# A change to a kernel

A Trainium2 kernel in Tile for eight cores. Each change is traced through the code before it is run; then its result is given, and at the end why.

## The inputs

From the reference program:

~~~python
kernel_name = 'mk_cond_seq_d1_seqx_r4_af4df1'
~~~

The reference program's inputs, by name, type and shape, before any split over the cores:

~~~text
x: bfloat16 [16, 256, 256]
cond_1024: bfloat16 [16, 256]
L0_cond_ln_g: bfloat16 [256]
L0_cond_ln_b: bfloat16 [256]
L0_cond_Wg: bfloat16 [256, 256]
L0_cond_bg: bfloat16 [256]
L0_cond_Wb: bfloat16 [256, 256]
L0_cond_bb: bfloat16 [256]
L0_cond_Wqkv: bfloat16 [768, 256]
L0_cond_bqkv: bfloat16 [768]
L0_cond_Wp: bfloat16 [256, 256]
L0_cond_bp: bfloat16 [256]
L0_cond_W1: bfloat16 [1024, 256]
L0_cond_b1: bfloat16 [1024]
L0_cond_W2: bfloat16 [256, 1024]
L0_cond_b2: bfloat16 [256]
~~~

## The kernel

This version passes the check below.

~~~python
from concourse import mybir
import concourse.bass as bass
from concourse.libnrt import (
    PhysicalAddress,
    get_dma_mask_from_physical,
    logical_to_physical_core_id,
)
AF = mybir.ActivationFunctionType
OP = mybir.AluOpType
ET = mybir.EngineType
BF = mybir.dt.bfloat16
F32 = mybir.dt.float32
PSUM = bass.MemoryType.PSUM
EPS = 1e-5
SHIFT = 64.0
H, HD = 16, 16
def input_shard_spec():
    ax = ("core_a", "core_b", "hbm")
    return {"x": (ax, None, None), "cond_1024": (ax, None)}
class Plan:
    LAT = {"PE": 0.20, "DVE": 0.14, "ACT": 0.16, "POOL": 0.16, "SP": 0.0}
    def __init__(self, slots):
        self.ops, self.slots = [], slots
    def op(self, eng, dur, prio, fn, deps=(), at=0.0, acq=None, rel=()):
        o = dict(eng=eng, dur=dur, prio=prio, fn=fn, deps=[d for d in deps if d], at=at, acq=acq, rel=list(rel), n=len(self.ops))
        self.ops.append(o)
        return o
    def run(self, heat, warm_at, heat_until):
        free = {e: 9.2 for e in self.LAT}
        avail = dict(self.slots)
        pending_rel = []
        todo, order, gaps = list(self.ops), [], []
        while todo:
            best = None
            for o in todo:
                if any("end" not in d for d in o["deps"]):
                    continue
                r = o["at"]
                for d in o["deps"]:
                    same = d["eng"] == o["eng"]
                    r = max(r, d["end"] + (0.0 if same and o["eng"] in ("PE", "SP") else self.LAT[d["eng"]]))
                if o["acq"]:
                    if avail[o["acq"]] == 0:
                        rel = [t for t, g in pending_rel if g == o["acq"]]
                        if not rel:
                            continue
                        r = max(r, min(rel))
                t = max(r, free[o["eng"]])
                o["r"], o["t"] = r, t
                if best is None or (t, o["prio"], o["n"]) < (best["t"], best["prio"], best["n"]):
                    best = o
            assert best is not None, [o["prio"] for o in todo]
            o = best
            if o["acq"]:
                if avail[o["acq"]]:
                    avail[o["acq"]] -= 1
                else:
                    pending_rel.remove(min(x for x in pending_rel if x[1] == o["acq"]))
            dur = o["dur"] * (1.63 if o["eng"] == "PE" and o["t"] < warm_at else 1.0)
            gap = o["t"] - free[o["eng"]]
            if o["eng"] == "PE" and gap > 0.1 and o["t"] < heat_until:
                n = max(1, int(round((1.0 if o["t"] < 11.5 else 0.85) * gap / (0.131 if o["t"] > warm_at else 0.213))))
                order.append((free["PE"], -1, heat(n)))
            o["end"] = o["t"] + dur
            free[o["eng"]] = o["end"]
            for tag in o["rel"]:
                pending_rel.append((o["end"] + 0.15, tag))
            for x in [x for x in pending_rel if x[0] <= o["t"]]:
                pending_rel.remove(x)
                avail[x[1]] += 1
            todo.remove(o)
            order.append((o["t"], o["n"], o["fn"]))
        order.sort(key=lambda x: (x[0], x[1]))
        return order
def kernel(tc, ins, outs):
    nc = tc.nc
    with (
        tc.tile_pool(name="const", bufs=1) as cp,
        tc.tile_pool(name="work", bufs=2) as wp,
        tc.tile_pool(name="pexp", bufs=4) as ep,
        tc.tile_pool(name="ps_s", bufs=2, space=PSUM) as ps_s,
        tc.tile_pool(name="ps_o", bufs=2, space=PSUM) as ps_o,
        tc.tile_pool(name="ps_m", bufs=2, space=PSUM) as ps_m,
        tc.manual_schedule(engines={ET.PE, ET.Activation, ET.DVE, ET.Pool, ET.SP}),
    ):
        body(tc, nc, ins, outs, cp, wp, ep, ps_s, ps_o, ps_m)
def body(tc, nc, ins, outs, cp, wp, ep, ps_s, ps_o, ps_m):
    out = outs[0]
    x = ins["x"]
    W = {k[8:]: v for k, v in ins.items() if k.startswith("L0_cond_")}
    V, G, P, S = nc.vector, nc.gpsimd, nc.tensor, nc.scalar
    pl = Plan({"s": 1, "O": 2, "m": 2})
    op = pl.op
    BASE = 8.7
    def sb(shape, dt, name):
        return cp.tile(shape, dt, name=name)
    xs = [sb([128, 2, 256], BF, f"xs{b}") for b in range(2)]
    wg = sb([128, 2, 256], BF, "wg")
    wb = sb([128, 2, 256], BF, "wb")
    wqkv = [sb([128, 3, 256], BF, f"wqkv{i}") for i in range(2)]
    wpr = sb([128, 2, 256], BF, "wpr")
    cond = sb([2, 256], BF, "cond")
    rows = sb([4, 256], BF, "rows")
    bqkv = sb([1, 768], BF, "bqkv")
    bpb = sb([128, 256], BF, "bpb")
    xb = [sb([128, 2, 256], BF, f"xb{b}") for b in range(2)]
    def ld_w(t, src):
        nc.sync.dma_start(out=t[:], in_=src.rearrange("(n p) d -> p n d", p=128))
    def ld_r(eng, i, n):
        eng.dma_start(out=rows[i : i + 1, :], in_=W[n][None, :])
    nc.sync.dma_start(out=xs[0][:], in_=x[0].rearrange("(p j) d -> p j d", p=128))
    ld_w(wg, W["Wg"])
    ld_w(wb, W["Wb"])
    nc.sync.dma_start(out=cond[:], in_=ins["cond_1024"][:, :])
    ld_w(wqkv[0], W["Wqkv"][0:384])
    ld_r(nc.sync, 3, "bb")
    ld_r(nc.sync, 1, "ln_b")
    nc.sync.dma_start(out=xs[1][:], in_=x[1].rearrange("(p j) d -> p j d", p=128))
    ld_w(wqkv[1], W["Wqkv"][384:768])
    ld_w(wpr, W["Wp"])
    nc.sync.dma_start(out=bpb[:], in_=W["bp"][None, :].broadcast_to([128, 256]))
    T_X0, T_WG, T_WB, T_COND, T_WQ0, T_ROWS, T_BQ, T_X1, T_WQ1, T_WP = 11.02, 11.45, 11.84, 11.86, 12.75, 13.0, 12.4, 13.7, 14.3, 17.5
    ident = sb([128, 128], BF, "ident")
    warm = sb([128, 256], BF, "warm")
    neghalf = sb([128, 2], F32, "neghalf")
    cmat = sb([128, 2, 2, 128], BF, "cmat")
    mcol = sb([128, 1], BF, "mcol")
    ones = sb([1, 128], BF, "ones")
    bq_pad = sb([1, 16, 32], BF, "bq_pad")
    bvr = sb([1, 256], BF, "bvr")
    wqT = sb([128, 2, 16, 32], BF, "wqT")
    wkT = sb([128, 2, 16, 32], BF, "wkT")
    wvT = sb([128, 2, 256], BF, "wvT")
    vaug = [sb([128, 2, 16, 17], BF, f"vaug{b}") for b in range(2)]
    kc = sb([128, 1], F32, "kc")
    V.memset(ident[:], 0.0)
    V.memset(warm[:], 0.0)
    V.memset(neghalf[:], -0.5)
    G.affine_select(
        out=ident[:], in_=ident[:], compare_op=OP.not_equal, fill=1.0, base=0,
        pattern=[[-1, 128]], channel_multiplier=1,
    )
    ld_r(G, 0, "ln_g")
    ld_r(G, 2, "bg")
    G.dma_start(out=bqkv[:], in_=W["bqkv"][None, :])
    V.memset(cmat[:], -1.0 / 256.0)
    V.memset(mcol[:], 1.0 / 256.0)
    V.memset(bq_pad[:], 0.0)
    for t in range(2):
        V.tensor_tensor(cmat[:, t, t, :], cmat[:, t, t, :], ident[:], op=OP.add)
    V.memset(bq_pad[0:1, :, 16:17], -SHIFT)
    V.memset(ones[:], 1.0)
    for b in range(2):
        V.memset(vaug[b][:, :, :, 16:17], 1.0)
    V.tensor_reduce(kc[:], ident[:].rearrange("p (i s) -> p s i", s=32)[:, 16, :], mybir.AxisListType.X, OP.add)
    zero = warm[:].rearrange("p (h s) -> p h s", s=16)
    for t in (wqT, wkT):
        for k in range(2):
            S.copy(t[:, k, :, 16:32], zero)
    pw = ps_s.tile([128, 2, 512], F32, name="pw", tag="s")
    hot = {"dst": pw[:, 0, 0:256]}
    def heat(n):
        def go():
            d = hot["dst"]
            if d is not None:
                for _ in range(n):
                    P.matmul(d, warm[:, 0:128], warm[:, 0 : d.shape[-1]], start=True, stop=True)
        return go
    T = {}
    def pt_(key, pool, shape, dt, tag):
        T[key] = pool.tile(shape, dt, name=key, tag=tag)
        return T[key]
    st = [sb([128, 2, 6], F32, f"st1{b}") for b in range(2)]
    mv = [sb([128, 2, 2], F32, f"mv1{b}") for b in range(2)]
    rs = [sb([128, 2], F32, f"rs1{b}") for b in range(2)]
    z = [sb([128, 2, 256], BF, f"z1{b}") for b in range(2)]
    zdep = [[], []]
    def ln1(b, prio, at):
        for j in range(2):
            def f1(j=j):
                V.bn_stats(st[b][:, j, :], xs[b][:, j, :])
            def f2(j=j):
                V.bn_aggr(mv[b][:, j, :], st[b][:, j, :])
            def f3(j=j):
                V.tensor_scalar(rs[b][:, j : j + 1], mv[b][:, j, 1:2], EPS, None, op0=OP.add)
            def f4(j=j):
                G.tensor_tensor(rs[b][:, j : j + 1], rs[b][:, j : j + 1], neghalf[:, 0:1], op=OP.pow)
            on_v = True
            def f5(j=j, eng=V if on_v else G):
                eng.tensor_scalar(z[b][:, j, :], xs[b][:, j, :], mv[b][:, j, 0:1], rs[b][:, j : j + 1], op0=OP.subtract, op1=OP.mult)
            a = op("DVE", 0.335, prio + j, f1, at=at[j])
            a = op("DVE", 0.075, prio + j - 1.5, f2, [a], at=15.2 if b else 0)
            a = op("DVE", 0.07, prio + j - 1.5, f3, [a])
            a = op("POOL", 0.505, prio + j, f4, [a])
            zdep[b].append(op("DVE" if on_v else "POOL", 0.256 if on_v else 1.19, prio + j - 1.5, f5, [a]))
    ln1(0, 2, (T_X0, T_X0))
    def transposes(dst, w, blocks, k):
        for n, i in enumerate(blocks):
            P.transpose(dst[:, k, 128 * n : 128 * n + 128], w[:, i, 128 * k : 128 * k + 128], ident[:])
    def wtrans(name, w, nb, prio, at, evs):
        def f(k):
            def go():
                if k == 0:
                    pt_(name, ps_m, [128, 2, 128 * nb], BF, "m")
                transposes(T[name], w, range(nb), k)
            return go
        a = op("PE", 0.066 * nb, prio, f(0), at=at, acq="m")
        a = op("PE", 0.066 * nb, prio, f(1), [a])
        r = []
        for n, (eng, dur, fn) in enumerate(evs):
            r.append(op(eng, dur, prio + 0.1 * n, (lambda fn=fn: fn(T[name])), [a] + r[-1:], rel=["m"] if n == len(evs) - 1 else []))
        return r
    wTg, wTb = sb([128, 2, 256], BF, "wTg"), sb([128, 2, 256], BF, "wTb")
    dg = wtrans("p_wg", wg, 2, 3, T_WG, [("ACT", 0.478, lambda p: S.copy(wTg[:], p[:]))])
    db = wtrans("p_wb", wb, 2, 4, T_WB, [("ACT", 0.478, lambda p: S.copy(wTb[:], p[:]))])
    def wq_half(i, prio, at, eng):
        e, d = (S.copy, 0.264) if eng == "ACT" else (V.tensor_copy, 0.331)
        hs = slice(8 * i, 8 * i + 8)
        def pv_(p, c):
            return p[:].rearrange("p k (h d c) -> p k h d c", h=8, c=3)[:, :, :, :, c]
        return wtrans(f"p_wqkv{i}", wqkv[i], 3, prio, at, [
            (eng, d, lambda p: e(wkT[:, :, hs, 0:16], pv_(p, 1))),
            (eng, d, lambda p: e(wqT[:, :, hs, 0:16], pv_(p, 0))),
            (eng, d, lambda p: e(wvT[:, :, 128 * i : 128 * i + 128].rearrange("p k (h d) -> p k h d", h=8), pv_(p, 2))),
        ])
    condT = sb([128, 2, 2], BF, "condT")
    cols = sb([128, 2, 4], F32, "cols")
    A = sb([128, 2, 2], F32, "A")
    B = sb([128, 2, 2], F32, "B")
    g_ = sb([128, 2, 2], F32, "g_")
    b_ = sb([128, 2, 2], F32, "b_")
    def f_pc():
        pc = pt_("pc", ps_o, [128, 2, 2], BF, "O")
        for c in range(2):
            P.transpose(pc[:, c, :], cond[:, 128 * c : 128 * c + 128], ident[0:2, 0:2])
    def f_pr():
        pr = pt_("pr", ps_o, [128, 2, 4], BF, "O")
        for c in range(2):
            P.transpose(pr[:, c, :], rows[:, 128 * c : 128 * c + 128], ident[0:4, 0:4])
    def f_pgb():
        pgb = pt_("pgb", ps_o, [128, 2, 2, 2], F32, "O")
        for i, wt in enumerate((wTg, wTb)):
            for c in range(2):
                for k in range(2):
                    P.matmul(pgb[:, i, c, :], wt[:, k, 128 * c : 128 * c + 128], condT[:, k, :], start=(k == 0), stop=(k == 1))
    def col(i):
        return cols[:, :, i : i + 1].broadcast_to([128, 2, 2])
    a = op("PE", 0.06, 5, f_pc, at=T_COND, acq="O")
    dc = op("DVE", 0.067, 2, lambda: V.tensor_copy(condT[:], T["pc"][:]), [a], rel=["O"])
    a = op("PE", 0.06, 5, f_pr, at=T_ROWS, acq="O")
    dr = op("DVE", 0.067, 2, lambda: V.tensor_copy(cols[:], T["pr"][:]), [a], rel=["O"])
    dgb = op("PE", 0.22, 6, f_pgb, [dc, dg[0], db[0]], acq="O")
    d1 = op("DVE", 0.073, 5, lambda: V.tensor_tensor(g_[:], T["pgb"][:, 0, :, :], col(2), op=OP.add), [dgb, dr])
    d2 = op("DVE", 0.073, 5.5, lambda: V.tensor_tensor(b_[:], T["pgb"][:, 1, :, :], col(3), op=OP.add), [dgb, dr, d1], rel=["O"])
    dA = op("DVE", 0.073, 5, lambda: V.tensor_tensor(A[:], g_[:], col(0), op=OP.mult), [d1])
    d3 = op("DVE", 0.073, 5, lambda: V.tensor_tensor(g_[:], g_[:], col(1), op=OP.mult), [dA])
    dB = op("DVE", 0.073, 5, lambda: V.tensor_tensor(B[:], g_[:], b_[:], op=OP.add), [d2, d3])
    dwq = [wq_half(0, 7, T_WQ0, "ACT"), wq_half(1, 16, T_WQ1, "ACT")]
    bqr = bqkv[:].rearrange("o (h d c) -> o h d c", h=H, c=3)
    bqc = sb([128, 4], F32, "bqc")
    bvc = sb([128, 2], F32, "bvc")
    def f_bqc():
        p = pt_("pbq", ps_o, [128, 6], F32, "O")
        for g in range(4):
            P.matmul(p[:, g : g + 1], bq_pad[:, 4 * g : 4 * g + 4, :], ones[:, 0:1], start=True, stop=True)
        for c in range(2):
            P.matmul(p[:, 4 + c : 5 + c], bvr[:, 128 * c : 128 * c + 128], ones[:, 0:1], start=True, stop=True)
    def f_bqe():
        V.tensor_copy(bqc[:], T["pbq"][:, 0:4])
        V.tensor_copy(bvc[:], T["pbq"][:, 4:6])
    a1 = op("POOL", 0.336, 6, lambda: G.tensor_copy(bq_pad[0:1, :, 0:16], bqr[:, :, :, 0]), at=T_BQ)
    a2 = op("POOL", 0.336, 7, lambda: G.tensor_copy(bvr[:].rearrange("o (h d) -> o h d", h=H), bqr[:, :, :, 2]), at=T_BQ)
    a = op("PE", 0.3, 11.5, f_bqc, [a1, a2], acq="O")
    dbq = op("DVE", 0.14, 9, f_bqe, [a], rel=["O"])
    for b in range(2):
        op("POOL", 1.2, 300, lambda b=b: G.tensor_tensor(xb[b][:], xs[b][:], bpb[:][:, None, :].broadcast_to([128, 2, 256]), op=OP.add), at=24.0)
    hc = [sb([128, 2, 256], BF, f"hc{b}") for b in range(2)]
    qT = [sb([128, 4, 256], BF, f"qT{b}") for b in range(2)]
    kT = [sb([128, 4, 256], BF, f"kT{b}") for b in range(2)]
    hf = [sb([128, 2], F32, f"hf{b}") for b in range(2)]
    hm = [sb([128, 2], BF, f"hm{b}") for b in range(2)]
    qb = [sb([128, 4], F32, f"qb{b}") for b in range(2)]
    vb = [sb([128, 2], F32, f"vb{b}") for b in range(2)]
    mz = sb([128, 2], F32, "mz")
    def h_all(b, prio):
        mtag, mpool = "O", ps_o
        def f_pm():
            pm = pt_(f"pm{b}", mpool, [128, 2], F32, mtag)
            for c in range(2):
                for t in range(2):
                    P.matmul(pm[:, c : c + 1], z[b][:, t, 128 * c : 128 * c + 128], mcol[:], start=(t == 0), stop=(t == 1))
        def f_z(c):
            def go():
                if c == 0:
                    if b == 0:
                        p = pt_("pz0", ps_s, [128, 2, 512], F32, "s")
                        T["pzv0"] = [p[:, 0, 0:256]]
                    else:
                        p = pt_("pz1", ps_m, [128, 2, 256], F32, "m")
                        T["pzv1"] = [p[:, i, :] for i in range(2)]
                elif b == 0:
                    T["pzv0"].append(pt_("pz0c", ps_m, [128, 256], F32, "m")[:])
                for t in range(2):
                    zt = z[b][:, t, 128 * c : 128 * c + 128]
                    if b == 0:
                        P.matmul(T["pzv0"][c], zt, cmat[:, t, :, :], start=(t == 0), stop=(t == 1))
                    else:
                        P.matmul(T["pzv1"][c][:, 128 * t : 128 * t + 128], zt, ident[:], start=True, stop=True)
            return go
        def f_hc(c):
            if b == 0:
                return lambda: V.tensor_scalar(hc[0][:, c, :], T["pzv0"][c], A[:, c, 0:1], None, op0=OP.mult)
            return lambda: V.tensor_scalar(hc[1][:, c, :], T["pzv1"][c], mz[:, c : c + 1], A[:, c, 1:2], op0=OP.subtract, op1=OP.mult)
        zc_ = 0.262 if b == 0 else 0.131
        am = op("PE", 0.11, prio - 0.1 if b else prio + 0.1, f_pm, zdep[b], acq=mtag)
        a0 = op("PE", zc_, prio, f_z(0), zdep[b], acq="s" if b == 0 else "m")
        a1 = op("PE", zc_, prio + 0.2, f_z(1), [a0], acq="m" if b == 0 else None)
        if b == 0:
            dh = [op("DVE", 0.392, prio, f_hc(0), [a0, dA])]
            dh.append(op("ACT", 0.358, prio, lambda: S.activation(hc[b][:, 1, :], T[f"pzv{b}"][1], AF.Copy, scale=A[:, 1, b : b + 1]), [a1, dA], rel=["m"]))
            am_ = am
        else:
            am_ = op("DVE", 0.067, prio - 1, lambda: V.tensor_copy(mz[:], T["pm1"][:]), [am])
            dh = [op("DVE", 0.45, prio, f_hc(0), [a1, dA, am_])]
            dh.append(op("DVE", 0.45, prio, f_hc(1), [a1, dA, am_], rel=["m"]))
        a = op("DVE", 0.071, prio - 1, lambda: V.tensor_tensor(hf[b][:], T[f"pm{b}"][:], A[:, :, b], op=OP.mult), [am_, dA], rel=[mtag])
        dm = op("DVE", 0.071, prio - 1, lambda: V.tensor_tensor(hm[b][:], hf[b][:], B[:, :, b], op=OP.add), [a, dB])
        return dh, dm
    def qbias(b, g0, ng, prio, dm, tag, pool):
        def f():
            p = pt_(f"pqb{b}{g0}", pool, [128, 4], F32, tag)
            for g in range(g0, g0 + ng):
                for k in range(2):
                    P.matmul(p[:, g : g + 1], wqT[:, k, 4 * g : 4 * g + 4, :], hm[b][:, k : k + 1], start=(k == 0), stop=(k == 1))
        a = op("PE", 0.055 * ng, prio, f, [dm] + [dwq[i][1] for i in range(2) if 2 * i < g0 + ng and 2 * i + 2 > g0], acq=tag)
        return op("DVE", 0.073, prio - 0.5, lambda: V.tensor_tensor(qb[b][:, g0 : g0 + ng], T[f"pqb{b}{g0}"][:, g0 : g0 + ng], bqc[:, g0 : g0 + ng], op=OP.add), [a, dbq], rel=[tag])
    def qk(b, which, g0, ng, prio, dh, dbias, act):
        wt, dst = (wqT, qT) if which == "q" else (wkT, kT)
        nm = f"p{which}{b}{g0}"
        inz = b == 0 and g0 == 0
        def f(g):
            def go():
                if g == 0 and inz:
                    T[nm] = T["pz0"][:, 1:2, 0:256] if which == "q" else pw[:, 1:2, 0:256]
                elif g == 0:
                    T[nm] = pt_(nm, ps_m, [128, ng, 256], F32, "m")[:]
                for k in range(2):
                    P.matmul(T[nm][:, g, :], wt[:, k, 4 * (g0 + g) : 4 * (g0 + g) + 4, :], hc[b][:, k, :], start=(k == 0), stop=(k == 1))
            return go
        w = dwq[g0 // 2][1 if which == "q" else 0]
        a = None
        for g in range(ng):
            a = op("PE", 0.262, prio, f(g), dh + [w, a], acq="m" if g == 0 and not inz else None)
        def ev():
            d, p = dst[b][:, g0 : g0 + ng, :], T[nm]
            if which == "q":
                V.tensor_tensor(d, p, qb[b][:, g0 : g0 + ng][:, :, None].broadcast_to([128, ng, 256]), op=OP.add)
            elif act:
                S.activation(d, p, AF.Identity, bias=kc[:])
            else:
                V.tensor_tensor(d, p, kc[:][:, :, None].broadcast_to([128, ng, 256]), op=OP.add)
        return op("ACT" if act else "DVE", 0.15 + 0.21 * ng if act else 0.07 + 0.267 * ng, prio - 0.4, ev, [a, dbias], rel=["s"] if inz else ["m"])
    def v_(b, c, prio, dh):
        nm = f"pv{b}{c}"
        def f():
            p = pt_(nm, ps_m, [128, 2, 128], F32, "m")
            for j in range(2):
                for k in range(2):
                    P.matmul(p[:, j, :], hc[b][:, k, 128 * j : 128 * j + 128], wvT[:, k, 128 * c : 128 * c + 128], start=(k == 0), stop=(k == 1))
        a = op("PE", 0.27, prio, f, dh + [dwq[c][2]], acq="m")
        return op("DVE", 0.331, prio - 0.4, lambda: V.tensor_copy(vaug[b][:, :, 8 * c : 8 * c + 8, 0:16], T[nm][:].rearrange("p j (h d) -> p j h d", d=HD)), [a], rel=["m"])
    def vbias(b, prio, dm):
        def f():
            tg, po = ("O", ps_o) if b == 0 else ("m", ps_m)
            p = pt_(f"pvb{b}", po, [128, 2], F32, tg)
            for c in range(2):
                for k in range(2):
                    P.matmul(p[:, c : c + 1], wvT[:, k, 128 * c : 128 * c + 128], hm[b][:, k : k + 1], start=(k == 0), stop=(k == 1))
        a = op("PE", 0.11, prio, f, [dm, dwq[0][2], dwq[1][2]], acq="O" if b == 0 else "m")
        return op("DVE", 0.073, prio - 0.4, lambda: V.tensor_tensor(vb[b][:], T[f"pvb{b}"][:], bvc[:], op=OP.add), [a, dbq], rel=["O" if b == 0 else "m"])
    units = []
    for hp in range(8):
        units.append((0, hp // 4, None, [(i, 0, 2 * hp + i, 0, 2) for i in range(2)]))
    for c in range(2):
        for j in range(2):
            for ip in range(2):
                units.append((1, c, j, [(i, 256 * gg, 8 * c + 4 * gg + 2 * ip + i, j, 1) for gg in range(2) for i in range(2)]))
    s_t, p_t, o_t = {}, {}, {}
    def scores(u):
        b, c, j, hs = units[u]
        s = s_t[u] = ps_s.tile([128, 2, 512], F32, name="s")
        if u == 0:
            o_tile((0, 0, None))
        for lo in range(0, len(hs), 2):
            for kt in range(2):
                for i, off, h, j0, nj in hs[lo : lo + 2]:
                    r, g, nq = 32 * (h % 4), h // 4, 128 * nj
                    P.matmul(
                        s[:, i, off + kt * nq : off + kt * nq + nq],
                        kT[b][r : r + 32, g, 128 * kt : 128 * kt + 128],
                        qT[b][r : r + 32, g, 128 * j0 : 128 * j0 + nq],
                        start=True, stop=True, tile_position=(r, 0),
                    )
    def expo(u):
        p = p_t[u] = ep.tile([128, 2, 512], BF, name="pe")
        S.activation(p[:], s_t[u][:], AF.Exp)
    def o_tile(key):
        if key not in o_t:
            o_t[key] = ps_o.tile([128, 512], F32, name="O", tag="O")
            hot["dst"] = o_t[key][:, 272:512]
    def oview(key):
        return o_t[key][:, 0:272].rearrange("p (j h d) -> p j h d", j=2, h=8)
    def okey(u):
        b, c, j, _ = units[u]
        return (b, c, j if b == 1 and c == 1 else None)
    def pv(u):
        b, c, j, hs = units[u]
        key = okey(u)
        o_tile(key)
        O, p = oview(key), p_t[u]
        for i, off, h, j0, nj in hs:
            for jj in range(nj):
                for kt in range(2):
                    o = off + kt * 128 * nj + 128 * jj
                    P.matmul(O[:, jj + (j0 if key[2] is None else 0), h % 8, :], p[:, i, o : o + 128], vaug[b][:, kt, h, :], start=(kt == 0), stop=(kt == 1))
        if u == 15:
            hot["dst"] = None
        elif okey(u + 1) != key:
            o_tile(okey(u + 1))
    aT, at_, rc_ = {}, {}, {}
    okf = sb([128, 2, 2, 2, 16], BF, "okf")
    onec = sb([128, 1], BF, "onec")
    fix = sb([128, 1026], BF, "fix")
    cnt = fix[0:1, 0:2].bitcast(mybir.dt.int32)
    FULL = 128 * 128
    okd = []
    V.memset(onec[:], 1.0)
    def flags(key, prio, dep):
        b, c, j = key
        js = slice(0, 2) if j is None else slice(j, j + 1)
        n = js.stop - js.start
        for i, (lim, cmp) in enumerate(((1e-30, OP.is_gt), (1e30, OP.is_lt))):
            def f(i=i, lim=lim, cmp=cmp):
                G.tensor_scalar(okf[:, i, b, js, 8 * c : 8 * c + 8], rc_[key][:, 0:n, :, 0], lim, None, op0=cmp)
            okd.append(op("POOL", 0.2, prio, f, [dep]))
    def count():
        def f1():
            pt_("pok", ps_m, [1, 128], F32, "m")
            P.matmul(T["pok"][:], onec[:], okf[:].rearrange("p i b j h -> p (i b j h)"), start=True, stop=True)
        def f2():
            with nc.allow_low_precision(reason="a count of 0/1 flags, at most 16384"):
                V.tensor_reduce(cnt, T["pok"][:], mybir.AxisListType.X, OP.add)
        a = op("PE", 0.05, 300, f1, okd, acq="m")
        return op("DVE", 0.2, 300, f2, [a], rel=["m"])
    def norm(key, prio, deps, dvb):
        b, c, j = key
        nj = 2 if j is None else 1
        def f1():
            if key == (1, 1, 1):
                hot["dst"] = ps_s.tile([128, 2, 512], F32, name="hot", tag="s")[:, 0, 0:256]
            rc = rc_[key] = wp.tile([128, 2, 8, 1], F32, name="rc", bufs=5)
            V.reciprocal(rc[:, 0:nj], oview(key)[:, 0:nj, :, 16:17])
        def f2():
            at = at_[key] = wp.tile([128, 2, 8, 16], BF, name="at")
            V.tensor_tensor(at[:, 0:nj], oview(key)[:, 0:nj, :, 0:16], rc_[key][:, 0:nj].broadcast_to([128, nj, 8, 16]), op=OP.mult)
        def f3():
            pt = pt_(f"pt{key}".replace("(", "").replace(")", "").replace(", ", "_"), ps_m, [128, 2, 128], BF, "m")
            T[("pt", key)] = pt
            for jj in range(nj):
                P.transpose(pt[:, jj, :], at_[key][:, jj].rearrange("p h d -> p (h d)"), ident[:])
        def f4():
            a = aT[key] = wp.tile([128, 2, 128], BF, name="aT", bufs=4)
            V.tensor_scalar(a[:, 0:nj, :], T[("pt", key)][:, 0:nj, :], vb[b][:, c : c + 1], None, op0=OP.add)
        a = op("DVE", 0.11 + 0.03 * nj, prio, f1, deps)
        flags(key, prio, a)
        a = op("DVE", 0.07 + 0.133 * nj, prio - 0.5, f2, [a], rel=["O"])
        a = op("PE", 0.066 * nj, prio, f3, [a], acq="m")
        return op("DVE", 0.13 + 0.064 * nj, prio - 0.5, f4, [a, dvb], rel=["m"])
    wpT = sb([128, 2, 256], BF, "wpT")
    AB = sb([128, 2, 2, 2], BF, "AB")
    ABt = sb([8, 128], BF, "ABt")
    ABr = sb([128, 2, 2, 256], BF, "ABr")
    ab_dram = nc.dram_tensor("ab_rows", [8, 128], BF)
    res = [sb([128, 512], BF, "res0"), sb([128, 256], BF, "res1"), sb([128, 256], BF, "res2")]
    def tail(b, j, prio, d0, d1, dwp, dab, r):
        nm = f"h1{b}{j}"
        last = (b, j) == (1, 1)
        tag = "s" if last else "m"
        t = {}
        def f_pre():
            h1 = pt_(nm, ps_s if last else ps_m, [128, 256], F32, "s" if last else "m")
            P.matmul(h1[:], ident[:], xb[b][:, j, :], start=True, stop=False)
        def f_mm(c):
            key, jj = ((b, c, None), j) if b == 0 or c == 0 else ((b, c, j), 0)
            return lambda: P.matmul(T[nm][:], aT[key][:, jj, :], wpT[:, c, :], start=False, stop=(c == 1))
        def f1():
            t["st"] = wp.tile([128, 6], F32, name="st2")
            V.bn_stats(t["st"][:], T[nm][:])
        def f2():
            t["mv"] = wp.tile([128, 2], F32, name="mv2")
            V.bn_aggr(t["mv"][:], t["st"][:])
        def f3():
            t["rs"] = wp.tile([128, 1], F32, name="rs2")
            V.tensor_scalar(t["rs"][:], t["mv"][:, 1:2], EPS, None, op0=OP.add)
        def f4():
            G.tensor_tensor(t["rs"][:], t["rs"][:], neghalf[:, 0:1], op=OP.pow)
        def f5():
            t["u"] = wp.tile([128, 256], F32, name="u")
            V.scalar_tensor_tensor(t["u"][:], T[nm][:], t["mv"][:, 0:1], ABr[:, b, 0, :], op0=OP.subtract, op1=OP.mult)
        def f6():
            t["v"] = wp.tile([128, 256], F32, name="v")
            V.tensor_tensor(t["v"][:], T[nm][:], ABr[:, b, 1, :], op=OP.add)
        def f7():
            V.scalar_tensor_tensor(r, t["u"][:], t["rs"][:, 0:1], t["v"][:], op0=OP.mult, op1=OP.add)
        a = op("PE", 0.131, prio, f_pre, [d0, dwp] + ([d1] if not last else [e_op[14]]), acq=tag)
        a = op("PE", 0.131, prio, f_mm(0), [a, d0])
        a = op("PE", 0.131, prio, f_mm(1), [a, d1])
        a1 = op("DVE", 0.331, prio, f1, [a])
        a2 = op("DVE", 0.075, prio - 0.5, f2, [a1])
        a3 = op("DVE", 0.07, prio - 0.5, f3, [a2])
        a4 = op("POOL", 0.505, prio, f4, [a3])
        a5 = op("DVE", 0.396, prio + 0.1, f5, [a2, a3, dab])
        a6 = op("DVE", 0.335, prio + 0.2, f6, [a5], rel=[tag])
        return op("DVE", 0.396, prio, f7, [a4, a6])
    dh0, dm0 = h_all(0, 10)
    s_op, e_op, v_op = {}, {}, {}
    qd, kd, vd = {}, {}, {}
    kd[0, 0] = qk(0, "k", 0, 1, 12, dh0, None, True)
    dqb00 = qbias(0, 0, 2, 11, dm0, "O", ps_o)
    qd[0, 0] = qk(0, "q", 0, 1, 13, dh0, dqb00, False)
    kd[0, 1] = qk(0, "k", 1, 1, 86, dh0, None, False)
    qd[0, 1] = qk(0, "q", 1, 1, 87, dh0, dqb00, False)
    vd[0, 0] = v_(0, 0, 99, dh0)
    dqb02 = qbias(0, 2, 2, 98, dm0, "O", ps_o)
    q2 = qk(0, "q", 2, 2, 109, dh0, dqb02, False)
    k2 = qk(0, "k", 2, 2, 110, dh0, None, True)
    qd[0, 2] = qd[0, 3] = q2
    kd[0, 2] = kd[0, 3] = k2
    vd[0, 1] = v_(0, 1, 128, dh0)
    ln1(1, 95, (13.6, 15.9))
    dh1, dm1 = h_all(1, 111)
    dqb1 = qbias(1, 0, 4, 112, dm1, "O", ps_o)
    qd[1, 0] = qd[1, 1] = qk(1, "q", 0, 2, 140, dh1, dqb1, False)
    kd[1, 0] = kd[1, 1] = qk(1, "k", 0, 2, 145, dh1, None, True)
    vd[1, 0] = v_(1, 0, 166, dh1)
    qd[1, 2] = qd[1, 3] = qk(1, "q", 2, 2, 172, dh1, dqb1, False)
    kd[1, 2] = kd[1, 3] = qk(1, "k", 2, 2, 176, dh1, None, False)
    vd[1, 1] = v_(1, 1, 200, dh1)
    dvb = [vbias(0, 100.5, dm0), vbias(1, 195, dm1)]
    dwp = wtrans("p_wp", wpr, 2, 17, T_WP, [("DVE", 0.331, lambda p: V.tensor_scalar(wpT[:], p[:], 1.0 / 16.0, None, op0=OP.mult))])[0]
    def f_ab1():
        for i, t in enumerate((A, B)):
            G.tensor_copy(AB[:, :, i, :].rearrange("p b c -> p c b"), t[:])
    def f_ab2():
        p = pt_("pab", ps_o, [8, 128], BF, "O")
        P.transpose(p[:], AB[:].rearrange("p b i c -> p (b i c)"), ident[:])
    def f_ab3():
        V.tensor_copy(ABt[:], T["pab"][:])
    def f_ab4():
        nc.sync.dma_start(out=ab_dram[:, :], in_=ABt[:])
        nc.sync.dma_start(out=ABr[:].rearrange("p b i d -> p (b i d)"), in_=ab_dram[:, :].rearrange("a b -> (a b)")[None, :].broadcast_to([128, 1024]))
    a = op("POOL", 0.25, 130, f_ab1, [dA, dB], at=17.0)
    a = op("PE", 0.07, 99.5, f_ab2, [a], acq="O")
    a = op("DVE", 0.131, 99.6, f_ab3, [a], rel=["O"])
    dab = op("SP", 5.0, 0, f_ab4, [a])
    for u in range(16):
        b, c, j, hs = units[u]
        gs = sorted({h // 4 for _, _, h, _, _ in hs})
        s_op[u] = op("PE", 0.33, 85 + 10 * u, lambda u=u: scores(u), [qd[b, g] for g in gs] + [kd[b, g] for g in gs], acq="s")
        e_op[u] = op("ACT", 0.904, 85 + 10 * u, lambda u=u: expo(u), [s_op[u]], rel=["s"])
        first = all(okey(w) != okey(u) for w in range(u))
        v_op[u] = op("PE", 0.22, 104 + 10 * u, lambda u=u: pv(u), [e_op[u], vd[b, c], v_op.get(u - 1)], acq="O" if first else None)
    gfix = sb([128, 8, 1026], BF, "gfix")
    gath = [sb([128, 8, 512], BF, "ga0"), sb([128, 8, 256], BF, "ga1"), sb([128, 8, 256], BF, "ga2")]
    ov = out.rearrange("(r b) (p j) d -> b j p r d", b=2, p=128)
    dst = [out.rearrange("(r b) (p j) d -> b p r (j d)", b=2, p=128)[0], ov[1, 0], ov[1, 1]]
    n00 = norm((0, 0, None), 145, [v_op[3]], dvb[0])
    n01 = norm((0, 1, None), 183, [v_op[7]], dvb[0])
    r00 = tail(0, 0, 196, n00, n01, dwp, dab, res[0][:, 0:256])
    r01 = tail(0, 1, 206, n00, n01, dwp, dab, res[0][:, 256:512])
    n10 = norm((1, 0, None), 222, [v_op[11]], dvb[1])
    n110 = norm((1, 1, 0), 240, [v_op[13]], dvb[1])
    r10 = tail(1, 0, 242, n10, n110, dwp, dab, res[1][:])
    n111 = norm((1, 1, 1), 250, [v_op[15]], dvb[1])
    r11 = tail(1, 1, 252, n10, n111, dwp, dab, res[2][:])
    with tc.collective(replica_groups=[list(range(8))], shared_outs=[g[:] for g in gath] + [gfix[:]], sems=4) as cc:
        def arms(*engines):
            for arm in tc.SwitchCoreId(engines, n=128):
                rank = arm.logical % 8
                base = arm.logical - rank
                phys = [logical_to_physical_core_id(base + r, arm.node_id_4) for r in range(8)]
                pas = [PhysicalAddress.from_phys(p) for p in phys]
                yield rank, pas[0], [get_dma_mask_from_physical(p, phys[0]) for p in phys]
        def send(sem, dst, src, rank, pa, masks):
            cc.remote_dma(dst, src, remote_sem=cc.sems[sem], pid=pa.pnc, routing_id=pa.rid, dma_engine_mask=masks[rank])
        def ship(u):
            for rank, pa, masks in arms(ET.Pool, ET.SP):
                if rank != 0:
                    send(u, gath[u][:, rank, :], res[u][:], rank, pa, masks)
                else:
                    if u == 0:
                        cc.wait_entry_barrier(synchronizes=[g[:] for g in gath] + [gfix[:]])
                    nc.sync.dma_start(out=dst[u][:, 0, :], in_=res[u][:])
                    cc.wait_inc(cc.sems[u], sum(m.bit_count() for m in masks[1:]), acquire=[gath[u][:]])
                    nc.sync.dma_start(out=dst[u][:, 1:8, :], in_=gath[u][:, 1:8, :])
        def slow():
            for b in range(2):
                for j in range(2):
                    qs = slice(128 * j, 128 * j + 128)
                    mx = wp.tile([128, 16], F32, name="f_mx")
                    mn = wp.tile([128, 4, 128], BF, name="f_mn")
                    V.memset(mn[:], 0.0)
                    for hp in range(8):
                        sc = ps_m.tile([128, 2, 256], F32, name="f_sc", tag="m")
                        for i in range(2):
                            h = 2 * hp + i
                            r, g = 32 * (h % 4), h // 4
                            P.matmul(sc[:, i, :], qT[b][r : r + 32, g, qs], kT[b][r : r + 32, g, :], start=True, stop=True, tile_position=(r, 0))
                        V.tensor_reduce(mx[:, 2 * hp : 2 * hp + 2], sc[:], mybir.AxisListType.X, OP.max)
                    V.tensor_scalar(mn[:].rearrange("p g (i s) -> p (g i) s", s=32)[:, :, 16], mx[:], -1.0, None, op0=OP.mult)
                    tp = ps_m.tile([128, 4, 128], BF, name="f_tp", tag="m")
                    for g in range(4):
                        P.transpose(tp[:, g, :], mn[:, g, :], ident[:])
                    V.tensor_tensor(qT[b][:, :, qs], qT[b][:, :, qs], tp[:], op=OP.add)
            for b in range(2):
                ft = wp.tile([128, 2, 2, 128], BF, name="f_aT")
                for c in range(2):
                    o = ps_m.tile([128, 512], F32, name="f_o", tag="m")[:, 0:272].rearrange("p (j h d) -> p j h d", j=2, h=8)
                    for h in range(8 * c, 8 * c + 8):
                        r, g = 32 * (h % 4), h // 4
                        sc = ps_m.tile([128, 2, 256], F32, name="f_sc", tag="m")
                        for t in range(2):
                            P.matmul(sc[:, t, :], kT[b][r : r + 32, g, 128 * t : 128 * t + 128], qT[b][r : r + 32, g, :], start=True, stop=True, tile_position=(r, 0))
                        p = wp.tile([128, 2, 256], BF, name="f_p")
                        S.activation(p[:], sc[:], AF.Exp)
                        for j in range(2):
                            for t in range(2):
                                P.matmul(o[:, j, h % 8, :], p[:, t, 128 * j : 128 * j + 128], vaug[b][:, t, h, :], start=(t == 0), stop=(t == 1))
                    rc = wp.tile([128, 2, 8, 1], F32, name="f_rc")
                    V.reciprocal(rc[:], o[:, :, :, 16:17])
                    at = wp.tile([128, 2, 8, 16], BF, name="f_at")
                    V.tensor_tensor(at[:], o[:, :, :, 0:16], rc[:].broadcast_to([128, 2, 8, 16]), op=OP.mult)
                    tp = ps_m.tile([128, 2, 128], BF, name="f_t", tag="m")
                    for j in range(2):
                        P.transpose(tp[:, j, :], at[:, j].rearrange("p h d -> p (h d)"), ident[:])
                    V.tensor_scalar(ft[:, c], tp[:], vb[b][:, c : c + 1], None, op0=OP.add)
                for j in range(2):
                    h1 = ps_m.tile([128, 256], F32, name="f_h", tag="m")
                    P.matmul(h1[:], ident[:], xb[b][:, j, :], start=True, stop=False)
                    for c in range(2):
                        P.matmul(h1[:], ft[:, c, j, :], wpT[:, c, :], start=False, stop=(c == 1))
                    fs = wp.tile([128, 6], F32, name="f_st")
                    V.bn_stats(fs[:], h1[:])
                    fm = wp.tile([128, 2], F32, name="f_mv")
                    V.bn_aggr(fm[:], fs[:])
                    fr = wp.tile([128, 1], F32, name="f_rs")
                    V.tensor_scalar(fr[:], fm[:, 1:2], EPS, None, op0=OP.add)
                    G.tensor_tensor(fr[:], fr[:], neghalf[:, 0:1], op=OP.pow)
                    fu = wp.tile([128, 256], F32, name="f_u")
                    V.scalar_tensor_tensor(fu[:], h1[:], fm[:, 0:1], ABr[:, b, 0, :], op0=OP.subtract, op1=OP.mult)
                    fv = wp.tile([128, 256], F32, name="f_v")
                    V.tensor_tensor(fv[:], h1[:], ABr[:, b, 1, :], op=OP.add)
                    V.scalar_tensor_tensor(fix[:, 2 + 512 * b + 256 * j : 258 + 512 * b + 256 * j], fu[:], fr[:, 0:1], fv[:], op0=OP.mult, op1=OP.add)
        def fixed(src, r):
            for b in range(2):
                G.dma_start(out=out[2 * r + b].rearrange("(p j) d -> p (j d)", p=128), in_=src[:, 2 + 512 * b : 514 + 512 * b])
        def finish():
            rv = nc.values_load(cnt, engines=[ET.PE, ET.Activation, ET.DVE, ET.Pool], min_val=0, max_val=FULL)
            with tc.If(rv < FULL) as unsafe:
                slow()
                for rank, pa, masks in arms(ET.Pool):
                    if rank != 0:
                        send(3, gfix[:, rank, :], fix[:], rank, pa, masks)
                    else:
                        fixed(fix, 0)
            with unsafe.Else():
                for rank, pa, masks in arms(ET.Pool):
                    if rank != 0:
                        send(3, gfix[0:16, rank, 0:2], fix[0:16, 0:2], rank, pa, masks)
            for rank, pa, masks in arms(ET.Pool):
                if rank == 0:
                    cc.wait_inc(cc.sems[3], sum(m.bit_count() for m in masks[1:]), acquire=[gfix[:]])
                    _, rvs = nc.values_load_multi_w_load_instructions(gfix[0:1, 1:8, 0:2].bitcast(mybir.dt.int32), engines=[ET.Pool], min_val=0, max_val=FULL)
                    total = rvs[0]
                    for v in rvs[1:]:
                        total = total + v
                    with tc.If(total < 7 * FULL):
                        for r in range(1, 8):
                            with tc.If(rvs[r - 1] < FULL):
                                fixed(gfix[:, r], r)
        for u, dep in enumerate((r01, r10, r11)):
            op("POOL", 0.1, 1000, lambda u=u: ship(u), [dep])
        count()
        V.memset(fix[:, 0:2], 0.0)
        order = pl.run(heat, 13.65, 1e9)
        for t, n, fn in order:
            fn()
        finish()
~~~

## The check

Each version is built for the chip and then run in the instruction-level simulator with its race detector on. The run must end, and the outputs must be finite and agree with the reference within bounds. A version can fail by a data race, a semaphore race, a deadlock, NaN or inf, wrong values, a read of memory that it has not written, or a refusal by the build. The simulator fills memory that was never written with NaN and refuses most reads of bytes that still belong to an earlier tile. Tile gives a tile its slot at its first write; tiles of one tag take their slots in the order in which the code first writes them, while other ready work may be reordered; a deadlock over slots is found when the kernel is built.

## Change 1, to the kernel above

~~~diff
--- before.py
+++ after.py
@@ -439,7 +439,7 @@
         b, c, j = key
         js = slice(0, 2) if j is None else slice(j, j + 1)
         n = js.stop - js.start
-        for i, (lim, cmp) in enumerate(((1e-30, OP.is_gt), (1e30, OP.is_lt))):
+        for i, (lim, cmp) in enumerate(((3e10, OP.is_gt), (1e30, OP.is_lt))):
             def f(i=i, lim=lim, cmp=cmp):
                 G.tensor_scalar(okf[:, i, b, js, 8 * c : 8 * c + 8], rc_[key][:, 0:n, :, 0], lim, None, op0=cmp)
             okd.append(op("POOL", 0.2, prio, f, [dep]))
~~~

### Trace

1. The diff has one hunk. In `flags`, the first pair goes from `(1e-30, OP.is_gt)` to `(3e10, OP.is_gt)`; the second, `(1e30, OP.is_lt)`, stays. It touches the immediate of the GpSimd `tensor_scalar` writing `okf[:, 0, b, js, 8c:8c+8]` from `rc_[key]`. No tile, tag, bank, semaphore, shape or planned duration alters.

2. Is the operand legal? 3e10 is a finite number far below the fp32 maximum, and the Trainium skill says an instruction immediate is fp32. `rc` is an SBUF F32 tile and `okf` an SBUF BF tile, so GpSimd meets no PSUM. The output is a 0/1 flag, exact in bf16. Legality is settled.

3. Which `rc` values occur? `kc` sums the identity columns at s=16, so it is 1 on partitions 16, 48, 80 and 112 and 0 elsewhere. `V.memset(bq_pad[0:1, :, 16:17], -SHIFT)` puts -64 on those q rows. Each score is q·k - 64 and the sum over 256 keys is 256·e^-64·mean(e^qk). Since e^-64 is 1.6e-28, `rc` is about 2.4e25 / mean(e^qk). The old test `rc > 1e-30` let q·k reach about 130. The new one needs a sum below 3.3e-11, so a single dominating key may reach q·k of about 40.

4. Do the inputs reach 40? `setup_float32` is not printed, so the scale of q·k is unknown. With moderate products every flag remains 1; with larger ones some become 0. Both branches have to be followed.

5. All flags 1: `okf` holds 2·2·2·16 = 128 columns. The key (0,0,None) fills j 0:2, h 0:8; (0,1,None) h 8:16; (1,0,None) likewise; (1,1,0) and (1,1,1) fill one j each. `count` multiplies by `onec` over 128 partitions and reduces to 16384 = `FULL`. `rv < FULL` is false, so the Else arm sends `fix[0:16, 0:2]`, as before the change.

6. Some flag 0: the count falls below 16384 and still lies within `min_val=0, max_val=FULL`. `slow()` then runs. Does it compute the same function? For b=0, j=0, `sc` gets q·k - 64 for heads 0 and 1 and `mx[:, 0:2]` takes its maxima; hp=7 ends with 14:16. `mn` is zeroed, then head 4g+i gets -max at column 32i+16 of group g. The transposes place this on q's shift row, which the add lowers to about -max(q·k). bf16 rounding there is one factor per query, which the division by the sum cancels. Scores become about 0 or below, sums about 1 or above: no inf and no zero divisor.

7. Are the slow-path inputs written? `qT`, `kT`, `vaug`, `vb`, `xb`, `wpT` and `ABr` are all written by ops in the plan, and the ones column of `vaug` by a `V.memset` ahead of it, all executed before `finish()`. `fix` columns are 2:258 for b=0, j=0, then 258:514, 514:770 and 770:1026, so all 1024 data columns are covered; columns 0:2 get `V.memset(fix[:, 0:2], 0.0)` before the order and the count afterwards. The send of `fix[:]` therefore reads written bytes.

8. Can the slow path stall on tag "m" with two slots? `o` keeps one, while eight `f_sc` tiles pass through the other, each freed after its `Exp`. `f_t` follows `o`'s last read by the multiply. The path is emitted identically in both versions, so slot allocation at build is the same; only the data picks the branch.

9. Receiver: every nonzero rank sends once on `cc.sems[3]` in either arm, and rank 0 waits for `sum(m.bit_count() for m in masks[1:])`, which is unaffected by the branch. Counts are read at `gfix[0:1, 1:8, 0:2]`; the row pitch is 2052 bytes, a multiple of 4. A mixed result gives `total < 7 * FULL` and `fixed(gfix[:, r], r)` only for flagged ranks, whose rows were sent whole. An unflagged rank's unsent columns are never read.

10. Do `fixed` and `ship` collide on `out`? Both write the same DRAM rows from different queues. Tile traces writes to `out` and orders write after write, so the corrected rows land last. How the builder tracks this across `If` arms is not printed; even the reverse order of the fast values would carry finite results while sums stay below 1e30.

11. Weighing: the edit narrows a guard whose failure selects an exact recomputation. The riskiest access is the newly likelier write of `out` by `fixed`, closed by the wait on `cc.sems[3]` with `acquire=[gfix[:]]` and Tile's ordering on `out`. A fault hidden in a seldom-run slow path is the remaining danger. Forecast: a pass.

Verdict before the run: it passes the check (chance of passing: 88 in 100).

### Result

The version failed with a data race.

~~~text
concourse.bass_interp.WorkerRaceCondition: Worker process crashed during simulation: 5 (exit code 1)
Worker 5 raised bass_rust.PsumBankConflict: PSUM bank conflict (core 4): PE WRITE(f_sc_1411) and the earlier PE WRITE(f_sc_1411) both use PSUM bank 6, partitions 0-31, and nothing orders them: the earlier instruction is PE instruction #816 and engine PE is only synchronized with PE instructions through #814. PSUM collision: two Tensor Engine matmuls from different row tiles (stationary operands at SBUF partitions 0 and 32, tiling mode 32x128) write the same PSUM bank quadrant (partitions 0-127 and 0-127) without ordering. The PE array runs different row tiles of one tiling mode concurrently; o [cut]
Prior Instruction I-1412 :  PE Matmult wait:S[DVE_88]>=99 out=[dt.float32@f_sc_1411_set:[[512, 128], [1, 256]]] in=[dt.bfloat16@kT0_198_set:[[1024, 32], [1, 256]], dt.bfloat16@qT0_196_set:[[1024, 32], [1, 128]]] start_tensor_calc=True stop_tensor_calc=True tile_size=(32, 128) tile_position=(0, 0) ldweights=False  layer=timed_kernel
Current Instruction I-1413 :  PE Matmult out=[dt.float32@f_sc_1411_set+256:[[512, 128], [1, 256]]] in=[dt.bfloat16@kT0_198_set+32768:[[1024, 32], [1, 256]], dt.bfloat16@qT0_196_set+32768:[[1024, 32], [1, 128]]] start_tensor_calc=True stop_tensor_calc=True tile_size=(32, 128) tile_position=(32, 0) ldweights=False  update:S[PE_88]+=2 layer=timed_kernel
Prior Instruction Traceback:
File "kernel.py", line 86, in kernel
body(tc, nc, ins, outs, cp, wp, ep, ps_s, ps_o, ps_m)
File "kernel.py", line 698, in body
finish()
File "kernel.py", line 670, in finish
slow()
File "kernel.py", line 618, in slow
P.matmul(sc[:, i, :], qT[b][r : r + 32, g, qs], kT[b][r : r + 32, g, :]
~~~

## Trying a fix

On core 4, I-1412 and I-1413 are unordered PE writes to bank 6. They are `slow()`'s two score matmuls for `hp=0`: heads 0 and 1 give `r=0` and `r=32`, while F32 `sc` `[128, 2, 256]` fills one 2 KiB bank. The second starts at `f_sc_1411_set+256` without a wait; PE is synchronized only through #814, before #816. The message is cut after "; o". The changed `3e10` limit lowered a count below `FULL` and exposed this old slip. A repair here can separate the row tiles by banks or completion. One `f_sc` tile per head does both within tag "m": neighbours get different slots, and a reused slot waits for DVE's reduction. The later `f_sc` loop keeps one `r` per tile and waits for `Exp`, so needs no mending.

~~~diff
--- before.py
+++ after.py
@@ -611,11 +611,9 @@
                     mn = wp.tile([128, 4, 128], BF, name="f_mn")
                     V.memset(mn[:], 0.0)
-                    for hp in range(8):
-                        sc = ps_m.tile([128, 2, 256], F32, name="f_sc", tag="m")
-                        for i in range(2):
-                            h = 2 * hp + i
-                            r, g = 32 * (h % 4), h // 4
-                            P.matmul(sc[:, i, :], qT[b][r : r + 32, g, qs], kT[b][r : r + 32, g, :], start=True, stop=True, tile_position=(r, 0))
-                        V.tensor_reduce(mx[:, 2 * hp : 2 * hp + 2], sc[:], mybir.AxisListType.X, OP.max)
+                    for h in range(16):
+                        sc = ps_m.tile([128, 256], F32, name="f_sc", tag="m")
+                        r, g = 32 * (h % 4), h // 4
+                        P.matmul(sc[:], qT[b][r : r + 32, g, qs], kT[b][r : r + 32, g, :], start=True, stop=True, tile_position=(r, 0))
+                        V.tensor_reduce(mx[:, h : h + 1], sc[:], mybir.AxisListType.X, OP.max)
                     V.tensor_scalar(mn[:].rearrange("p g (i s) -> p (g i) s", s=32)[:, :, 16], mx[:], -1.0, None, op0=OP.mult)
                     tp = ps_m.tile([128, 4, 128], BF, name="f_tp", tag="m")
~~~

Each `f_sc` now has one matmul and one reduction. Heads h and h+1 use different banks, and head h+2 waits for head h's reduction, so differing rows never meet unordered. The 16 columns of `mx` are still all written, and tag "m" keeps two one-bank slots, so PSUM does not grow. The main risk is a second fault hidden in the newly executed fallback, especially the order between `fixed` and `ship` on `out`; the local repair itself carries little risk. Chance of passing: 77 in 100.

The patched version passed the check.

The pass confirms that per-head tiles clear the reported conflict; the patched version was not run on a chip. It is a cure: row tiles now use separate banks or follow a reduction. The raised limit stays. Each tile now holds one head instead of two, so the max loop has at most two heads in flight instead of four and needs sixteen reductions per block instead of eight. No other printed place needs mending.

## Why change 1 failed

The rule, stated by the message and by the PSUM page of the Trainium skill: two TensorE writes from different row tiles of one tiling mode must not be in flight together in one bank and quadrant. Queue order alone does not keep them apart.

A chip is harmed too: that page gives error 1004 as measured at 4 or more fp32 columns per matmul; here there are 256.

In the first kernel the same lines were built but, with limit `1e-30`, evidently not executed.

The trace in hindsight. Step 6 followed the failing trip, "`sc` gets q·k - 64 for heads 0 and 1", but only its arithmetic. It never evaluated `r` for those heads nor asked which bank the two halves share. Its word "lowers" is also wrong wherever max(q·k) is below 64: there the add raises the shift row from -64 to about -max(q·k), which has no part in this fault. Step 8 treated the tag "m" tiles only as slots that might stall; being emitted identically says nothing about a race once the branch executes. Step 11 did name a fault in the seldom-run path as the danger, without searching for it.

The printed code showed the contrast. The fast `scores` indexes `s[:, i, ...]` of a `[128, 2, 512]` F32 tile, so each i has its own bank, and the heads it adds at another `gg` share `h % 4` for the same i.

Step 4 left open whether flags clear; the run shows that some do. Step 10's doubt about writes to `out` showed up as no fault in the run of the patched version.

To carry over. When a changed threshold can send execution into a branch that otherwise stays idle, check that branch for races as new code: for matmuls with `tile_position`, compute the row tile and PSUM bank of each neighbouring pair, since different row tiles of one tiling mode in one bank and quadrant are not kept apart by queue order.
